# A change to a kernel

A Trainium2 kernel in raw Bass. Each change is traced through the code before it is run; then its result is given, and at the end why.

## The inputs

The reference program's inputs, by name, type and shape:

~~~text
x: float32 [32, 100, 128]
ctx_1024: float32 [32, 1444, 128]
mask_BxS2_bf1: bool [32, 1444]
g_xattn: float32 [2]
g_ffn: float32 [2]
L0_xattn_Wq1: float32 [128, 128]
L0_xattn_Wk1: float32 [128, 128]
L0_xattn_Wv1: float32 [128, 128]
L0_xattn_Wq2: float32 [128, 128]
L0_xattn_Wk2: float32 [128, 128]
L0_xattn_Wv2: float32 [128, 128]
L0_xattn_fc1_w: float32 [128, 128]
L0_xattn_fc1_b: float32 [128]
L0_xattn_fc2_w: float32 [128, 128]
L0_xattn_fc2_b: float32 [128]
L0_xattn_ln1_g: float32 [128]
L0_xattn_ln1_b: float32 [128]
L0_xattn_ln2_g: float32 [128]
L0_xattn_ln2_b: float32 [128]
L0_xattn_ln3_g: float32 [128]
L0_xattn_ln3_b: float32 [128]
L0_ffn_w_gate: float32 [512, 128]
L0_ffn_w_up: float32 [512, 128]
L0_ffn_w_down: float32 [128, 512]
L1_xattn_Wq: float32 [128, 128]
L1_xattn_bq: float32 [128]
L1_xattn_Wk: float32 [128, 128]
L1_xattn_bk: float32 [128]
L1_xattn_Wv: float32 [128, 128]
L1_xattn_bv: float32 [128]
L1_xattn_Wo: float32 [128, 128]
L1_xattn_bo: float32 [128]
L1_ffn_Wq: float32 [128, 128]
L1_ffn_bq: float32 [128]
L1_ffn_Wk: float32 [128, 128]
L1_ffn_bk: float32 [128]
L1_ffn_Wv: float32 [128, 128]
L1_ffn_bv: float32 [128]
L1_ffn_Wo: float32 [128, 128]
L1_ffn_bo: float32 [128]
L1_ffn_gW: float32 [128, 8]
L1_ffn_gb: float32 [8]
L1_ffn_W1: float32 [8, 128, 256]
L1_ffn_b1: float32 [8, 256]
L1_ffn_W2: float32 [8, 256, 128]
L1_ffn_b2: float32 [8, 128]
L1_ffn_ln1_g: float32 [128]
L1_ffn_ln1_b: float32 [128]
L1_ffn_ln2_g: float32 [128]
L1_ffn_ln2_b: float32 [128]
~~~

## The kernel

This version passes the check below. Parts that the changes do not touch are left out, as marked.

~~~python
from contextlib import ExitStack
import concourse.bass as bass
from concourse import mybir
F32 = mybir.dt.float32
F32R = mybir.dt.float32r
BF16 = mybir.dt.bfloat16
U8 = mybir.dt.uint8
U32 = mybir.dt.uint32
ALU = mybir.AluOpType
ACT = mybir.ActivationFunctionType
AX = mybir.AxisListType
D = 128
T = 100
S = 1444
BATCH = 32
GROUP = 4
GROUPS = BATCH // GROUP
TG = GROUP * T
# ... lines 19 to 21 left out
KT = -(-S // D)
REST = S - (KT - 1) * D
CHUNK = 482
SPAD = 3 * CHUNK
# ... lines 26 to 29 left out
INNER = 512
# ... lines 31 to 34 left out
ROUND = 12582912.0
# ... lines 36 to 40 left out
TILES_ROW = 6
LEFT = 32
# ... lines 43 to 47 left out
A_NORMS, A_TURNS, UNITS = 6, 5, BATCH // GROUP
C_NORMS, C_TURNS = 3, 3
# ... lines 50 to 56 left out
CCOL = {n: i for i, n in enumerate(CNAMES)}
# ... lines 58 to 70 left out
Q_PARTS = ((0, 136), (136, 132), (268, 132))
# ... lines 72 to 83 left out
moe_g_ready moe_h_ready moe_y_psum os_ready out_ready out_scaled r_used sub_ready u_ready w_ready w_stored
wo_psum x_ready xb_ready xin_ready yT_psum yT_ready y_back_psum y_ready y_scaled
""".split()
A_SIGNALS = """
# ... lines 88 to 94 stand in the diff
        def sb(name, shape, dt=F32):
            return ctx.enter_context(nc.sbuf_tensor(name, shape, dt))
        def dram(name, shape):
            return nc.dram_tensor(name, shape, F32, kind="Internal").ap()
        def places(name, count):
            return [ctx.enter_context(nc.semaphore(f"{name}{p}")) for p in range(count)]
        t = Shared()
        t.sem = {n: ctx.enter_context(nc.semaphore(n)) for n in SIGNALS}
        t.ct_loaded, t.ks_loaded = places("ct_loaded", 2), places("ks_loaded", 2)
        t.att_stored = places("att_stored", GROUP)
        t.qrow_loaded, t.mask_loaded = places("qrow_loaded", 2), places("mask_loaded", 2)
        t.psum = ctx.enter_context(nc.psum_tensor("psum", [D, 8, 512], F32))
        pen_dram = dram("pen_scratch", [BATCH, S])
        x1 = dram("x1_scratch", [T, BATCH, D])
# ... lines 109 to 119 left out
        t.tanhs = sb("tanhs", [T, 4])
        t.ones = sb("ones", [D, D])
        t.cut_row = sb("cut_row", [1, D], BF16)
        t.xbq = sb("xbq", [D, 8])
        t.carrier = sb("carrier", [1, 1])
        t.ident = t.K[:, K_ID:K_ID + D]
        t.mask16 = t.K[:, K_M16:K_M16 + HEADS]
        def w(name):
            return t.W[:, WCOL[name]:WCOL[name] + D]
        def col(name):
            return t.C[:, CCOL[name]:CCOL[name] + 1]
        def row(name):
            return t.R[:, RROW[name]:RROW[name] + D].unsqueeze(1).to_broadcast([T, GROUP, D])
        def bank(b, rows=D, cols=512, at=0):
            return t.psum[0:rows, b, at:at + cols]
        def tok_bank(b):
            return t.psum[0:T, b, :].rearrange("p (j d) -> p j d", j=GROUP)
        def ts_(j, n=T):
            return slice(j * n, (j + 1) * n)
        def linker(dve, chain):
            state = {"n": 0, "base": 0}
            def link(ins, plain=False):
                state["n"] += 1
                ins.then_inc(chain, 1)
                dve.wait_ge(chain, state["base"] + state["n"])
                if plain:
                    nc.vector.memset(t.carrier[:, :], 0.0)
            return link, state
        t.w, t.col, t.row, t.bank, t.tok_bank, t.ts_, t.linker = w, col, row, bank, tok_bank, ts_, linker
# ... lines 149 to 152 left out
def setup(nc, t, mask, wpack, cpack, rpack, kpack, b2, wgu, pen_dram):
    with ExitStack() as ctx:
        sem, wscale = t.sem, t.wscale
# ... lines 156 to 185 left out
        def _(pe):
            mm = nc.tensor.matmul
# ... lines 188 to 194 left out
        def _(dve):
            v = nc.vector
            link, state = t.linker(dve, sem["setup_chain"])
            ts = v.tensor_scalar
# ... lines 199 to 214 left out
def stage_a(nc, t, x, ctxn, ctxt, x1, h3t):
    with ExitStack() as ctx:
        def sb(name, shape, dt=F32):
            return ctx.enter_context(nc.sbuf_tensor("a_" + name, shape, dt))
        psum, K, wscale, tanhs, ident = t.psum, t.K, t.wscale, t.tanhs, t.ident
        w, col, row, bank, tok_bank = t.w, t.col, t.row, t.bank, t.tok_bank
# ... lines 221 to 223 left out
        sem = {n: nc.alloc_semaphore(name=n) for n in A_SIGNALS}
        ct_loaded, cn_loaded, x_loaded = places("a_ct_loaded", 3), places("a_cn_loaded", 3), places("a_x_loaded", UNITS)
        var, rstd_ready, shifted, normed = (places(n, A_NORMS) for n in ("a_var", "a_rstd", "a_shifted", "a_normed"))
        turned, tokT = places("a_turned", A_TURNS), places("a_tokT", A_TURNS)
        x1_stored, h3t_stored = places("x1_stored", 4), places("h3t_stored", 2)
        XIN = sb("XIN", [T, UNITS, GROUP, D])
        Y = sb("Y", [T, UNITS, GROUP, D])
        RT = sb("RT", [D, UNITS, TG])
        CT = sb("CT", [D, 3, SPAD])
        CN = sb("CN", [D, 3, KT, D])
        P = sb("P", [D, 2 * SPAD + 2 * KT * T])
        H = sb("H", [T, 3, GROUP, D])
# ... lines 236 to 242 stand in the diff
        HQT = sb("HQT", [D, 2, TG], BF16)
        AQ = sb("AQ", [T, 2, INNER])
        AQT = sb("AQT", [D, 2, TG], BF16)
# ... lines 246 to 252 left out
        sm = sb("sm", [T, 2, 12, GROUP])
        rsum = sb("rsum", [T, BATCH])
        peak = sb("peak", [T, 2, 2])
# ... lines 256 to 262 stand in the diff
        consts = sb("consts", [T, 3])
        bias2 = sb("bias2", [T, D])
        PJ = P[0:T, 0:2 * SPAD].rearrange("p (m k) -> p m k", m=2)
        PTA = P[:, 2 * SPAD:].rearrange("p (m k t) -> p m k t", m=2, k=KT)
        RT1 = P[:, 0:2 * TG].rearrange("p (m c) -> p m c", m=2)
        VS = P[0:T, 2 * TG:2 * TG + 2 * INNER].rearrange("p (m j d) -> p m j d", m=2, j=GROUP)
# ... lines 269 to 278 stand in the diff
                for step, lag in steps:
                    if 0 <= tick - lag < UNITS:
                        step(tick - lag)
        @block.sync
        def _(sp):
            def load_ctx(m):
                sp.dma_start(CT[:, m % 3, 0:S], ctxt[m]).then_inc(ct_loaded[m % 3], 16)
                sp.dma_start(CN[:, m % 3, 0:KT - 1, :],
                             ctxn[m][0:(KT - 1) * D, :].rearrange("(k p) d -> p k d", p=D)).then_inc(cn_loaded[m % 3], 16)
                sp.dma_start(CN[0:REST, m % 3, KT - 1, :], ctxn[m][(KT - 1) * D:S, :]).then_inc(cn_loaded[m % 3], 16)
            for u in range(UNITS):
                sp.dma_start(XIN[:, u, :, :], x[:, u * GROUP:(u + 1) * GROUP, :]).then_inc(x_loaded[u], 16)
            sp.wait_ge(sem["a_cleared"], 1)
            for m in range(BATCH):
                if m >= 3:
                    sp.wait_ge(sem["z2T_psum"], m - 2)
                load_ctx(m)
# ... lines 296 to 302 stand in the diff
            for place in range(4):
                sp.wait_ge(x1_stored[place], 16 * UNITS // 4)
            for place in range(2):
                sp.wait_ge(h3t_stored[place], 16 * UNITS // 2)
        @block.gpsimd
        def _(pool):
# ... lines 309 to 312 left out
            pl.tensor_tensor(bias2[:, :], t.R[:, RROW["ln2b"]:RROW["ln2b"] + D], t.R[:, RROW["fc2b"]:RROW["fc2b"] + D], ALU.add)
# ... lines 314 to 316 left out
            def rstd(k):
                def step(u):
                    pool.wait_ge(var[k], u + 1)
                    pl.tensor_tensor(rs[:, k, u % 2, :], ve[:, k, u % 2, :], half[:, :], ALU.pow).then_inc(rstd_ready[k], 1)
                    pool.wait_ge(rstd_ready[k], u + 1)
                    pl.tensor_tensor(nb[:, k, u % 2, :], vm[:, k, u % 2, :], rs[:, k, u % 2, :], ALU.mult).then_inc(shifted[k], 1)
                return step
            def gain1(u):
                pool.wait_ge(normed[1], u + 1)
                pl.tensor_tensor(Y[:, u, :, :], Y[:, u, :, :], row("ln1g"), ALU.mult).then_inc(sem["scaled1"], 1)
                pool.wait_ge(sem["scaled1"], u + 1)
                pl.tensor_tensor(Y[:, u, :, :], Y[:, u, :, :], row("ln1b"), ALU.add).then_inc(sem["y1_ready"], 1)
# ... lines 329 to 347 stand in the diff
                def step(u):
                    p = u % 2
                    act.wait_ge(shifted[k], u + 1)
                    for j in range(GROUP):
                        last = nc.scalar.activation(dst(u)[:, j, :], src(u)[:, j, :], ACT.Identity,
                                                    scale=rs[:, k, p, j:j + 1], bias=nb[:, k, p, j:j + 1])
                    last.then_inc(normed[k], 1)
                return step
            def turned0(u):
                act.wait_ge(turned[0], u + 1)
                nc.scalar.copy(HT[:, u % 2, :], bank(0, D, TG)).then_inc(tokT[0], 1)
# ... lines 359 to 361 left out
            def exponent1(u):
                p = u % 2
                act.wait_ge(sem["sm1_ready"], u + 1)
                for j in range(GROUP):
                    last = nc.scalar.activation(E1[:, p, j, :], E1[:, p, j, :], ACT.Exp, scale=DK_SCALE,
                                                bias=sm[:, p, 1, j:j + 1], accum_out=sm[:, p, 2, j:j + 1])
# ... lines 368 to 370 left out
                nc.scalar.copy(RT[:, u, :], bank(7, D, TG)).then_inc(sem["rT2_ready"], 1)
# ... lines 372 to 374 left out
                act.wait_ge(sem["v1_psum"], u + 1)
                nc.scalar.copy(VS[:, u % 2, :, :], tok_bank(2)).then_inc(sem["v1_ready"], 1)
            def weights1(u):
                act.wait_ge(sem["e1T_psum"], u + 1)
                nc.scalar.copy(E1T[:, u % 2, :], bank(5, T, TG)).then_inc(sem["e1T_ready"], 1)
# ... lines 380 to 382 left out
            def cut_row(m):
                act.wait_ge(sem["len2_ready"], m + 1)
                if m:
                    act.wait_ge(sem["s2m_psum"], m)
                nc.scalar.activation(prow[:, :], key_pos[:, :], ACT.Relu, bias=zsum[:, m % 2:m % 2 + 1]).then_inc(sem["row_ready"], 1)
            def probabilities(m):
# ... lines 389 to 396 stand in the diff
                if r == 0 and m >= 2:
                    act.wait_ge(sem["z2T_psum"], m - 1)
                if r < 2:
                    nc.scalar.copy(PTA[:, m % 2, 4 * r:4 * r + 4, :],
                                   bank(6 + r, D, TG).rearrange("p (k t) -> p k t", k=4)).then_inc(sem["pT_ready"], 1)
# ... lines 402 to 425 stand in the diff
            def turned4(u):
                act.wait_ge(turned[4], u + 1)
                if u >= 2:
                    act.wait_ge(h3t_stored[u % 2], 16 * (u // 2))
                nc.scalar.copy(HOUT[:, u % 2, :], bank(0, D, TG)).then_inc(sem["hout_ready"], 1)
            def gate(j):
                def step(u):
                    m = u * GROUP + j
                    act.wait_ge(sem["gu_psum"], m + 1)
                    act.wait_ge(sem["factors_ready"], u + 1)
                    nc.scalar.activation(EG[:, m % 8, :], bank(4 + 2 * (m % 2), T, INNER), ACT.Silu,
                                         scale=sm[:, u % 2, 6, j:j + 1]).then_inc(sem["eg_ready"], 1)
                return step
            def quantised(j):
                def step(u):
                    m = u * GROUP + j
                    act.wait_ge(sem["inner_ready"], u + 1)
                    nc.scalar.activation(AQ[:, m % 2, :], EG[:, m % 8, :], ACT.Identity, scale=sm[:, u % 2, 10, j:j + 1],
                                         bias=consts[:, 2:3]).then_inc(sem["aq_ready"], 1)
                return step
            def inner_turned(j):
                def step(u):
                    m = u * GROUP + j
                    act.wait_ge(sem["aqT_psum"], m + 1)
                    if m >= 2:
# ... lines 451 to 463 stand in the diff
            def turn(b, src, signal):
                for j in range(GROUP):
                    last = nc.tensor.transpose(bank(b, D, T, j * T), src[:, j, :], ident[0:T, 0:T])
                last.then_inc(signal, 1)
            def lengths(u):
                pe.wait_ge(sem["len1_ready"], u + 1)
                mm(bank(3 + u % 2, T, GROUP, TG), t.ones[0:1, 0:T], len1[:, u % 2, :], start=True, stop=True).then_inc(sem["len1_psum"], 1)
# ... lines 471 to 474 left out
                pe.wait_ge(sem["y1_ready"], u + 1)
                if u:
                    pe.wait_ge(sem["rT2_ready"], u)
# ... lines 478 to 481 left out
                    pe.wait_ge(sem["v1_ready"], u)
# ... lines 483 to 485 left out
                last.then_inc(sem["v1_psum"], 1)
# ... lines 487 to 499 left out
                    pe.wait_ge(sem["sm1_ready"], u - 1)
# ... lines 501 to 503 left out
            def weigh1(u):
                pe.wait_ge(sem["e1T_ready"], u + 1)
                pe.wait_ge(sem["v1_ready"], u + 1)
                if u:
                    pe.wait_ge(var[1], u)
                for j in range(GROUP):
                    last = mm(bank(6, T, D, j * D), E1T[:, u % 2, t.ts_(j)], VS[:, u % 2, j, :], start=True, stop=True)
# ... lines 511 to 597 stand in the diff
                    mm(bank(b, T), HQT[:, u % 2, t.ts_(j)], t.wq_int[:, 0:INNER], start=True, stop=True)
                    mm(bank(b + 1, T), HQT[:, u % 2, t.ts_(j)], t.wq_int[:, INNER:2 * INNER], start=True, stop=True)\
                        .then_inc(sem["gu_psum"], 1)
                return step
            def down(j):
                def step(u):
# ... lines 604 to 607 left out
                    for c in range(4):
                        x_ = nc.tensor.transpose(bank(3, D, T, c * T), AQ[:, m % 2, c * D:(c + 1) * D], ident[0:T, 0:T])
                    x_.then_inc(sem["aqT_psum"], 1)
                    if j == 0 and u:
                        pe.wait_ge(var[5], u)
                    pe.wait_ge(sem["aqT_ready"], m + 1)
                    for c in range(4):
                        x_ = mm(bank(2, T, D, j * D), AQT[:, m % 2, t.ts_(c)],
# ... lines 616 to 625 stand in the diff
            v = nc.vector
            link, state = t.linker(dve, sem["a_chain"])
            ts = v.tensor_scalar
            dve.wait_ge(sem["a_cleared"], 1)
            ts(consts[:, 0:1], wscale[0:T, 3:4], 0.5, None, ALU.mult)
            ts(consts[:, 1:2], wscale[0:T, 5:6], tanhs[:, 2:3], None, ALU.mult)
            link(v.memset(consts[:, 2:3], ROUND))
            def moments(k, u, src):
# ... lines 634 to 650 left out
            def mask_scores(u):
# ... lines 652 to 662 left out
                ts(s[:, 1, :], s[:, 0, :], -DK_SCALE, None, ALU.mult).then_inc(sem["sm1_ready"], 1)
            def residual1(u):
                p = u % 2
                dve.wait_ge(sem["z1_psum"], u + 1)
                link(v.reciprocal(sm[:, p, 2, :], sm[:, p, 2, :]))
                for j in range(GROUP):
                    last = v.scalar_tensor_tensor(out=U[:, p, j, :], in0=tok_bank(6)[:, j, :], scalar=sm[:, p, 2, j:j + 1],
                                                  in1=H[:, u % 3, j, :], op0=ALU.mult, op1=ALU.add)
# ... lines 671 to 719 stand in the diff
            def inner(j):
                def step(u):
                    m = u * GROUP + j
                    s = sm[:, u % 2, :, :]
# ... lines 724 to 729 left out
                    link(v.tensor_reduce(s[:, 8, j:j + 1], E, AX.X, ALU.max, apply_absolute_value=True))
                return step
            def scale_inner(u):
                s = sm[:, u % 2, :, :]
                link(ts(s[:, 9, :], s[:, 8, :], 1e-5, 1.0 / 127.0, ALU.max, ALU.mult))
# ... lines 735 to 750 stand in the diff
QUERY_SLOTS = (((0, 0), (1, 0), (2, 0), (3, 5)), ((4, 0), (5, 5)), ((6, 0),), ())
def main_maxima():
    used, mains = [0, 0], []
# ... lines 754 to 769 left out
    after = not last or j + 2 < GROUP
# ... lines 771 to 794 left out
def stage_b(nc, t, ctxt, mask, pen_dram, h3t, att):
    with ExitStack() as ctx:
        def sb(name, shape, dt=F32):
            return ctx.enter_context(nc.sbuf_tensor("b_" + name, shape, dt))
        sem, psum, K, W, xbq = t.sem, t.psum, t.K, t.W, t.xbq
        w, col, bank, ts_ = t.w, t.col, t.bank, t.ts_
        HT = sb("HT", [D, TG])
# ... lines 802 to 805 left out
        CT = sb("CT", [D, 2, SPAD])
# ... lines 807 to 849 left out
        def _(sp):
# ... lines 851 to 864 left out
            def stack_maxima(g, j):
                sp.wait_ge(sem["nm_ready"], g * GROUP + (j + 1))
                for r, part in enumerate((NMH, NML)):
                    rows = slice(MAX_ROW + 4 * r, MAX_ROW + 4 * r + ROW + 1, ROW)
# ... lines 869 to 910 left out
        def _(pool):
# ... lines 912 to 941 left out
            def divide(g, j):
# ... lines 943 to 952 left out
                bias = t.C[:, CCOL["xv0"]:CCOL["xv0"] + 2].unsqueeze(2).to_broadcast([D, 2, 2 * T])
# ... lines 954 to 1227 left out
        def sb(name, shape, dt=F32):
            return ctx.enter_context(nc.sbuf_tensor("c_" + name, shape, dt))
        def places(name, count):
            return [ctx.enter_context(nc.semaphore(f"{name}{p}")) for p in range(count)]
        psum, K, tanhs, ident = t.psum, t.K, t.tanhs, t.ident
        w, col, row, bank, tok_bank = t.w, t.col, t.row, t.bank, t.tok_bank
        sem = {n: ctx.enter_context(nc.semaphore(n)) for n in C_SIGNALS}
        var, rstd_ready, shifted, normed = (places(n, C_NORMS) for n in ("c_var", "c_rstd", "c_shifted", "c_normed"))
        turned, tokT = places("c_turned", C_TURNS), places("c_tokT", C_TURNS)
        loaded, stored, g_loaded = places("c_loaded", 2), places("c_stored", 2), places("c_g_loaded", 2)
        XIN = sb("XIN", [T, 2, GROUP, D])
        AIN = sb("AIN", [D, 2, TG])
        X = sb("X", [T, UNITS, GROUP, D])
        Y = sb("Y", [T, UNITS, GROUP, D])
        YT = sb("YT", [D, UNITS, TG])
        H = sb("H", [T, 3, GROUP, D])
        HT = sb("HT", [D, TG])
# ... lines 1245 to 1252 left out
        U = sb("U", [T, 2, GROUP, D])
        U2 = sb("U2", [T, 2, GROUP, D])
        U3 = sb("U3", [T, 2, GROUP, D])
# ... lines 1256 to 1262 left out
        rows = sb("rows", [T, 3, D])
        peak = sb("peak", [T, 2, 8])
# ... lines 1265 to 1267 left out
        sm = sb("sm", [T, 2, 2, GROUP])
# ... lines 1269 to 1275 left out
        SLOTS = 2 * GROUP
# ... lines 1277 to 1327 left out
            def rstd(k, u):
                pool.wait_ge(var[k], u + 1)
                pl.tensor_tensor(rs[:, k, u % 2, :], ve[:, k, u % 2, :], half[:, :], ALU.pow).then_inc(rstd_ready[k], 1)
# ... lines 1331 to 1385 left out
            def normalise(k, u, src, dst):
                p = u % 2
                act.wait_ge(shifted[k], u + 1)
                for j in range(GROUP):
                    last = nc.scalar.activation(dst[:, j, :], src[:, j, :], ACT.Identity, scale=rs[:, k, p, j:j + 1],
                                                bias=nb[:, k, p, j:j + 1])
                last.then_inc(normed[k], 1)
# ... lines 1393 to 1421 left out
            def keep(k):
                act.wait_ge(sem["fpT_psum"], k + 1)
                if k >= 2:
                    act.wait_ge(sem["fo_psum"], k - 1)
                nc.scalar.copy(PT[:, k % 2, :, :], psum[0:T, 4:6, 0:TG]).then_inc(sem["fpT_ready"], 1)
# ... lines 1427 to 1436 left out
            def turned2(u):
                act.wait_ge(turned[2], u + 1)
                nc.scalar.copy(YT[:, u, :], bank(7, D, TG)).then_inc(tokT[2], 1)
# ... lines 1440 to 1447 left out
            def rectify(n):
                u, e = divmod(n, EXPERTS)
                for f in range(2):
                    act.wait_ge(sem["moe_h_psum"], 2 * n + f + 1)
                    if f == 0 and n >= 2:
                        act.wait_ge(sem["moe_y_psum"], n - 1)
                    c = CB1 + 2 * e + f
                    nc.scalar.activation(HE[:, n % 2, f, :], bank((2 * n + f) % 4, D, TG), ACT.Relu,
                                         bias=t.C[:, c:c + 1]).then_inc(sem["moe_h_ready"], 1)
# ... lines 1457 to 1516 left out
            def turn(src, signal):
                for j in range(GROUP):
                    last = nc.tensor.transpose(bank(7, D, T, j * T), src[:, j, :], ident[0:T, 0:T])
                last.then_inc(signal, 1)
# ... lines 1521 to 1616 left out
            def outer(u):
                pe.wait_ge(tokT[1], u + 1)
                pe.wait_ge(sem["fu_ready"], min((u + 1) * GROUP + 1, BATCH))
                project(7, OT, w("fo"), sem["wo_psum"])
            def turn2(u):
                pe.wait_ge(sem["y_ready"], u + 1)
                if u + 2 < UNITS:
                    pe.wait_ge(sem["fv_ready"], u + 3)
                elif u < LAST:
                    pe.wait_ge(sem["r_used"], u + 1)
                else:
                    pe.wait_ge(sem["r_used"], UNITS)
                turn(Y[:, u], turned[2])
            def gate(u):
                pe.wait_ge(tokT[2], u + 1)
                pe.wait_ge(sem["fu_ready"], min((u + 2) * GROUP, BATCH))
                project(7, YT[:, u], t.W[:, WGATE:WGATE + EXPERTS], sem["gate_psum"], EXPERTS)
# ... lines 1634 to 1730 left out
            def moments(k, u, src):
                p = u % 2
                for j in range(GROUP):
                    last = v.bn_stats(stats_[:, k, p, j, :], src[:, j, :])
                link(last, plain=True)
                for j in range(GROUP):
                    last = v.bn_aggr(mv[:, k, p, j, :], stats_[:, k, p, j, :])
                link(last)
                ts(ve[:, k, p, :], mv[:, k, p, :, 1], EPS, None, ALU.add).then_inc(var[k], 1)
# ... lines 1740 to 1904 left out
        stack, bias = np.zeros((D, D), f), np.zeros(D, f)
# ... lines 1906 to 1914 left out
    cols = {"fc1": a["L0_xattn_fc1_b"], "xq": a["L1_xattn_bq"][row_dims], "xk": a["L1_xattn_bk"][row_dims], "xv0": bv[0].reshape(D), "xv1": bv[1].reshape(D),
            "fq": a["L1_ffn_bq"], "fk": a["L1_ffn_bk"], "fv": a["L1_ffn_bv"]}
    cpack = np.stack([cols[n] for n in CNAMES] + list(a["L1_ffn_b1"].reshape(FT, D)) + bq, axis=1)
    rows = {"ln1g": a["L0_xattn_ln1_g"], "ln1b": a["L0_xattn_ln1_b"], "ln2g": a["L0_xattn_ln2_g"], "ln2b": a["L0_xattn_ln2_b"],
            "ln3g": a["L0_xattn_ln3_g"], "ln3b": a["L0_xattn_ln3_b"], "fc2b": a["L0_xattn_fc2_b"], "xbo": a["L1_xattn_bo"],
            "fbo": a["L1_ffn_bo"], "fln1g": a["L1_ffn_ln1_g"], "fln1b": a["L1_ffn_ln1_b"],
            "fln2g": a["L1_ffn_ln2_g"], "fln2b": a["L1_ffn_ln2_b"]}
# ... lines 1922 to 1929 left out
    row = p % ROW
# ... lines 1931 to 1958 left out
~~~

## The check

Each version is built for the chip and then run in the instruction-level simulator with its race detector on. The run must end, and the outputs must be finite and agree with the reference within bounds. A version can fail by a data race, a semaphore race, a deadlock, NaN or inf, wrong values, a read of memory that it has not written, or a refusal by the build. The simulator fills memory that was never written with NaN and refuses most reads of bytes that still belong to an earlier tile.

## Change 1, to the kernel above

~~~diff
--- before.py
+++ after.py
@@ -88,7 +88,7 @@
 a_chain a_cleared a_out_ready aqT_psum aqT_ready aq_ready down_psum e1T_psum e1T_ready e1_ready e2_ready eg_ready
 f1_psum f1_ready f2_psum factors_ready gu_psum gu_used hout_ready inner_ready len1_psum len1_ready len2_ready
 max2_ready pT_psum pT_ready quant_ready r2_psum rT2_ready rT_ready r_psum row_ready s1_psum s2_psum s2m_psum scaled1
-scaled2 scaled3 sm1_ready v1_psum v1_ready y1_ready y2_ready y3_ready yb_ready z1_psum z2T_psum z2T_ready z2_psum
+scaled2 scaled3 sm1_ready v1_psum v1_ready y1_ready y2_ready y3_ready z1_psum z2T_psum z2T_ready z2_psum
 """.split()
 def build(nc, x, ctxn, ctxt, mask, wpack, cpack, rpack, kpack, w1, w2, b2, wgu, out):
     with ExitStack() as ctx:
@@ -236,7 +236,7 @@
         U = sb("U", [T, 2, GROUP, D])
         HT = sb("HT", [D, 2, TG])
         HT2 = sb("HT2", [D, 2, TG])
-        Y2 = sb("Y2", [T, 2, GROUP, D])
+        Y3 = sb("Y3", [T, 2, GROUP, D])
         YB = sb("YB", [T, 2, GROUP, D])
         UQ = sb("UQ", [T, 2, GROUP, D])
         U5 = sb("U5", [T, 2, GROUP, D])
@@ -256,7 +256,7 @@
         len1 = sb("len1", [1, 2, GROUP])
         zeros = sb("zeros", [1, 2, 4])
         zsum = sb("zsum", [1, 2])
-        nz = sb("nz", [1, 3, CHUNK], BF16)
+        nz = sb("nz", [1, 3, 512], BF16)
         prow = sb("prow", [1, SPAD], BF16)
         key_pos = sb("key_pos", [1, SPAD])
         half = sb("half", [T, GROUP])
@@ -269,10 +269,19 @@
         E1 = P[0:T, 1824:1824 + 2 * TG].rearrange("p (m j k) -> p m j k", m=2, j=GROUP)
         E1T = P[0:T, 2624:2624 + 2 * TG].rearrange("p (m c) -> p m c", m=2)
         EG = CN[0:T, :, :, :].rearrange("p a b c -> p (a b c)")[:, 0:8 * INNER].rearrange("p (m c) -> p m c", m=8)
-        flat = CT[0:T, :, :].rearrange("p a b -> p (a b)")
-        X = flat[:, 0:4 * INNER].rearrange("p (m j d) -> p m j d", m=4, j=GROUP)
-        U3 = flat[:, 4 * INNER:6 * INNER].rearrange("p (m j d) -> p m j d", m=2, j=GROUP)
-        Y3 = flat[:, 6 * INNER:8 * INNER].rearrange("p (m j d) -> p m j d", m=2, j=GROUP)
+        SLOTS = BATCH + 2 * (UNITS + 3)
+        def due(s, lag):
+            u, rest = divmod(s - lag, GROUP)
+            return u - 1 if rest == 0 and 1 <= u <= UNITS else None
+        def hop(s, rows, cols):
+            return bank(5 if s < BATCH else 1, rows, cols)
+        def hop_tokens(s):
+            return tok_bank(5 if s < BATCH else 1)
+        def chunks(m):
+            parts = [(c, 2 * (m % 2) + c, min(512, SPAD - 512 * c)) for c in range(3)]
+            return parts if m % 2 == 0 else parts[1:] + parts[:1]
+        def all_scores(m):
+            return psum[0:T, 2 * (m % 2):2 * (m % 2) + 3, :].rearrange("p b c -> p (b c)")[:, 0:SPAD]
         block = ctx.enter_context(nc.Block())
         def ticks(steps, count):
             for tick in range(count):
@@ -296,7 +305,7 @@
             for u in range(UNITS + 1):
                 if u < UNITS:
                     sp.wait_ge(sem["a_out_ready"], u + 1)
-                    sp.dma_start(x1[:, u * GROUP:(u + 1) * GROUP, :], X[:, u % 4, :, :]).then_inc(x1_stored[u % 4], 16)
+                    sp.dma_start(x1[:, u * GROUP:(u + 1) * GROUP, :], XIN[:, u, :, :]).then_inc(x1_stored[u % 4], 16)
                 if u:
                     sp.wait_ge(sem["hout_ready"], u)
                     sp.dma_start(h3t[:, (u - 1) * TG:u * TG], HOUT[:, (u - 1) % 2, :]).then_inc(h3t_stored[(u - 1) % 2], 16)
@@ -329,19 +338,30 @@
             def gain2(u):
                 p = u % 2
                 pool.wait_ge(normed[2], u + 1)
-                pl.tensor_tensor(Y2[:, p, :, :], Y2[:, p, :, :], row("ln2g"), ALU.mult).then_inc(sem["scaled2"], 1)
+                if u >= 2:
+                    pool.wait_ge(var[3], u - 1)
+                pl.tensor_tensor(Y[:, u, :, :], Y[:, u, :, :], row("ln2g"), ALU.mult).then_inc(sem["scaled2"], 1)
                 pool.wait_ge(sem["scaled2"], u + 1)
-                pl.tensor_tensor(U[:, p, :, :], Y2[:, p, :, :], row("ln2b"), ALU.add).then_inc(sem["y2_ready"], 1)
-                pl.tensor_tensor(YB[:, p, :, :], Y2[:, p, :, :], bias2[:, :].unsqueeze(1).to_broadcast([T, GROUP, D]), ALU.add)\
-                    .then_inc(sem["yb_ready"], 1)
+                pl.tensor_tensor(YB[:, p, :, :], Y[:, u, :, :], bias2[:, :].unsqueeze(1).to_broadcast([T, GROUP, D]), ALU.add)
+                pl.tensor_tensor(Y[:, u, :, :], Y[:, u, :, :], row("ln2b"), ALU.add).then_inc(sem["y2_ready"], 1)
             def gain3(u):
                 p = u % 2
                 pool.wait_ge(normed[3], u + 1)
                 pl.tensor_tensor(Y3[:, p, :, :], Y3[:, p, :, :], row("ln3g"), ALU.mult).then_inc(sem["scaled3"], 1)
                 pool.wait_ge(sem["scaled3"], u + 1)
                 pl.tensor_tensor(Y3[:, p, :, :], Y3[:, p, :, :], row("ln3b"), ALU.add).then_inc(sem["y3_ready"], 1)
+            def front(s):
+                for lag, step in ((1, rstd(2)), (6, rstd(3)), (2, gain2), (7, gain3), (8, rstd(4))):
+                    if due(s, lag) is not None:
+                        step(due(s, lag))
             ticks(((rstd(0), 0), (gain1, 3), (rstd(1), 2)), UNITS + 3)
-            ticks(((gain3, 1), (rstd(2), 0), (rstd(4), 1), (gain2, 0), (rstd(5), 3), (rstd(3), 0)), UNITS + 3)
+            for m in range(BATCH):
+                front(m)
+            for tick in range(UNITS + 3):
+                front(BATCH + 2 * tick)
+                if 2 <= tick < UNITS + 2:
+                    rstd(5)(tick - 2)
+                front(BATCH + 2 * tick + 1)
         @block.scalar
         def _(act):
             def normalise(k, src, dst):
@@ -389,8 +409,7 @@
                 act.wait_ge(sem["max2_ready"], m + 1)
                 if m >= 2:
                     act.wait_ge(sem["pT_psum"], (m - 1) * 3)
-                nc.scalar.activation(PJ[:, m % 2, :].rearrange("p (c k) -> p c k", c=3),
-                                     psum[0:T, 3 * (m % 2):3 * (m % 2) + 3, 0:CHUNK], ACT.Exp,
+                nc.scalar.activation(PJ[:, m % 2, :], all_scores(m), ACT.Exp,
                                      scale=DK_SCALE, bias=peak[:, m % 2, 1:2], accum_out=rsum[:, m:m + 1]).then_inc(sem["e2_ready"], 1)
             def keep(m, r):
                 act.wait_ge(sem["pT_psum"], m * 3 + r + 1)
@@ -402,24 +421,40 @@
                 else:
                     nc.scalar.copy(PTA[:, m % 2, 8:11, :], bank(6, D, 3 * T).rearrange("p (k t) -> p k t", k=3))
                     nc.scalar.copy(PTA[0:REST, m % 2, 11, :], bank(6, REST, T, 3 * T)).then_inc(sem["pT_ready"], 1)
+            def result(m):
+                act.wait_ge(sem["z2T_psum"], m + 1)
+                nc.scalar.copy(RT[:, m // GROUP, t.ts_(m % GROUP)], bank(7, D, T, TG)).then_inc(sem["z2T_ready"], 1)
+            def turned2(s, u):
+                act.wait_ge(turned[2], u + 1)
+                nc.scalar.copy(HT[:, u % 2, :], hop(s - 1, D, TG)).then_inc(tokT[2], 1)
+            def rectify(s, u):
+                act.wait_ge(sem["f1_psum"], u + 1)
+                nc.scalar.activation(HT2[:, u % 2, :], hop(s, D, TG), ACT.Relu, bias=col("fc1")).then_inc(sem["f1_ready"], 1)
+            def front_start(s):
+                if due(s, 4) is not None:
+                    turned2(s, due(s, 4))
+            def front_middle(s):
+                if due(s, 4) is not None:
+                    rectify(s, due(s, 4))
+                if due(s, 9) is not None:
+                    normalise(4, lambda u: XIN[:, u], lambda u: Y[:, u])(due(s, 9))
+                if due(s, 2) is not None:
+                    normalise(2, lambda u: Y[:, u], lambda u: Y[:, u])(due(s, 2))
+                if due(s, 7) is not None:
+                    normalise(3, lambda u: U[:, u % 2], lambda u: Y3[:, u % 2])(due(s, 7))
             cut_row(0)
             probabilities(0)
             for m in range(BATCH):
+                front_start(m)
                 keep(m, 0)
-                keep(m, 1)
                 if m + 1 < BATCH:
                     cut_row(m + 1)
+                keep(m, 1)
                 keep(m, 2)
-                act.wait_ge(sem["z2T_psum"], m + 1)
-                nc.scalar.copy(RT[:, m // GROUP, t.ts_(m % GROUP)], bank(7, D, T, TG)).then_inc(sem["z2T_ready"], 1)
+                front_middle(m)
                 if m + 1 < BATCH:
                     probabilities(m + 1)
-            def turned2(u):
-                act.wait_ge(turned[2], u + 1)
-                nc.scalar.copy(HT[:, u % 2, :], bank(0, D, TG)).then_inc(tokT[2], 1)
-            def rectify(u):
-                act.wait_ge(sem["f1_psum"], u + 1)
-                nc.scalar.activation(HT2[:, u % 2, :], bank(0, D, TG), ACT.Relu, bias=col("fc1")).then_inc(sem["f1_ready"], 1)
+                result(m)
             def turned3(u):
                 act.wait_ge(turned[3], u + 1)
                 nc.scalar.activation(HQT[:, u % 2, :], bank(0, D, TG), ACT.Copy, bias=-ROUND).then_inc(tokT[3], 1)
@@ -451,13 +486,30 @@
                         act.wait_ge(sem["down_psum"], m - 1)
                     nc.scalar.activation(AQT[:, m % 2, :], bank(3, D, TG), ACT.Copy, bias=-ROUND).then_inc(sem["aqT_ready"], 1)
                 return step
-            ticks(((normalise(3, lambda u: U3[:, u % 2], lambda u: Y3[:, u % 2]), 1),
-                   (quantised(0), 3), (quantised(1), 3), (inner_turned(0), 3), (quantised(2), 3), (inner_turned(1), 3),
-                   (quantised(3), 3), (inner_turned(2), 3), (turned4, 4),
-                   (normalise(2, lambda u: U[:, u % 2], lambda u: Y2[:, u % 2]), 0),
-                   (inner_turned(3), 3), (normalise(4, lambda u: X[:, u % 4], lambda u: H[:, u % 3]), 1),
-                   (gate(2), 2), (turned2, 0), (rectify, 0), (gate(3), 2), (turned3, 1), (gate(0), 1),
-                   (normalise(5, lambda u: X[:, u % 4], lambda u: U5[:, u % 2]), 3), (gate(1), 1)), UNITS + 4)
+            for tick in range(UNITS + 3):
+                s = BATCH + 2 * tick
+                def at(step, lag):
+                    if 0 <= tick - lag < UNITS:
+                        step(tick - lag)
+                front_start(s)
+                at(quantised(0), 2)
+                at(quantised(1), 2)
+                at(inner_turned(0), 2)
+                front_middle(s)
+                at(quantised(2), 2)
+                at(inner_turned(1), 2)
+                at(quantised(3), 2)
+                at(inner_turned(2), 2)
+                front_start(s + 1)
+                at(turned4, 3)
+                at(inner_turned(3), 2)
+                at(gate(2), 1)
+                front_middle(s + 1)
+                at(gate(3), 1)
+                at(turned3, 0)
+                at(gate(0), 0)
+                at(normalise(5, lambda u: XIN[:, u], lambda u: U5[:, u % 2]), 2)
+                at(gate(1), 0)
         @block.tensor
         def _(pe):
             mm = nc.tensor.matmul
@@ -511,87 +563,119 @@
                 last.then_inc(sem["z1_psum"], 1)
             ticks(((lengths, 1), (turn0, 0), (turn1, 3), (project1, 0), (rotate2, 3), (turn_weights, 1), (scores1, 0),
                    (weigh1, 1)), UNITS + 3)
-            def scores(m):
+            def score(m, part):
                 u, j = divmod(m, GROUP)
-                if m < 2:
-                    pe.wait_ge(sem["rT2_ready"], UNITS)
-                else:
-                    pe.wait_ge(sem["e2_ready"], m - 1)
-                pe.wait_ge(ct_loaded[m % 3], (m // 3 + 1) * 16)
-                for c in range(3):
-                    mm(bank(3 * (m % 2) + c, T, CHUNK), RT[:, u, t.ts_(j)], CT[:, m % 3, c * CHUNK:(c + 1) * CHUNK],
-                       start=True, stop=True).then_inc(sem["s2_psum"], 1)
+                c, b, size = chunks(m)[part]
+                if part == 0:
+                    if m < 2:
+                        pe.wait_ge(sem["rT2_ready"], UNITS)
+                    else:
+                        pe.wait_ge(sem["e2_ready"], m - 1)
+                    pe.wait_ge(ct_loaded[m % 3], (m // 3 + 1) * 16)
+                if part == 2 and m:
+                    pe.wait_ge(sem["e2_ready"], m)
+                mm(bank(b, T, size), RT[:, u, t.ts_(j)], CT[:, m % 3, 512 * c:512 * c + size],
+                   start=True, stop=True).then_inc(sem["s2_psum"], 1)
             def cut(m):
                 pe.wait_ge(sem["row_ready"], m + 1)
-                for c in range(3):
-                    last = mm(bank(3 * (m % 2) + c, T, CHUNK), t.cut_row[:, 0:T],
-                              prow[:, c * CHUNK:(c + 1) * CHUNK], start=False, stop=True, skip_group_check=True)
+                for c, b, size in chunks(m):
+                    last = mm(bank(b, T, size), t.cut_row[:, 0:T], prow[:, 512 * c:512 * c + size],
+                              start=False, stop=True, skip_group_check=True)
                 last.then_inc(sem["s2m_psum"], 1)
+            def turn_keys(m, r):
+                if r == 1 and m:
+                    pe.wait_ge(sem["z2T_ready"], m)
+                if r == 2:
+                    pe.wait_ge(sem["pT_ready"], m * 3 + 1)
+                for k in range(4 * r, 4 * r + 4):
+                    rows = D if k < KT - 1 else REST
+                    x_ = nc.tensor.transpose(bank(6 + r % 2, rows, T, (k % 4) * T), PJ[:, m % 2, k * D:k * D + rows],
+                                             ident[0:T, 0:T])
+                x_.then_inc(sem["pT_psum"], 1)
             def weigh(m, first, last):
                 for k in range(first, last):
                     rows = D if k < KT - 1 else REST
                     x_ = mm(bank(7, D, T, TG), CN[0:rows, m % 3, k, :], PTA[0:rows, m % 2, k, :],
                             start=(k == 0), stop=(k == KT - 1))
                 return x_
-            scores(0)
+            def values2(s, u):
+                pe.wait_ge(sem["z2T_ready"], (u + 1) * GROUP)
+                if u:
+                    pe.wait_ge(sem["f1_ready"], u)
+                for j in range(GROUP):
+                    last = mm(hop_tokens(s)[:, j, :], RT[:, u, t.ts_(j)], w("v2"), start=True, stop=True)
+                last.then_inc(sem["z2_psum"], 1)
+            def turn2(s, u):
+                pe.wait_ge(sem["y2_ready"], u + 1)
+                if u:
+                    pe.wait_ge(var[3], u)
+                for j in range(GROUP):
+                    last = nc.tensor.transpose(hop(s, D, TG)[:, t.ts_(j)], Y[:, u, j, :], ident[0:T, 0:T])
+                last.then_inc(turned[2], 1)
+            def hidden(s, u):
+                pe.wait_ge(tokT[2], u + 1)
+                mm(hop(s, D, TG), w("fc1"), HT[:, u % 2, :], start=True, stop=True).then_inc(sem["f1_psum"], 1)
+            def outer(s, u):
+                pe.wait_ge(sem["f1_ready"], u + 1)
+                pe.wait_ge(var[2], min(u + 2, UNITS))
+                for j in range(GROUP):
+                    last = mm(hop_tokens(s)[:, j, :], HT2[:, u % 2, t.ts_(j)], w("fc2"), start=True, stop=True)
+                last.then_inc(sem["f2_psum"], 1)
+            def first_hop(s):
+                if due(s, 4) is not None:
+                    hidden(s, due(s, 4))
+            def second_hop(s):
+                if due(s, 0) is not None:
+                    values2(s, due(s, 0))
+                if due(s, 3) is not None:
+                    turn2(s, due(s, 3))
+                if due(s, 5) is not None:
+                    outer(s, due(s, 5))
+            for part in range(3):
+                score(0, part)
             cut(0)
+            score(1, 0)
+            score(1, 1)
             for m in range(BATCH):
+                pe.wait_ge(sem["e2_ready"], m + 1)
                 if m + 1 < BATCH:
-                    scores(m + 1)
-                pe.wait_ge(sem["e2_ready"], m + 1)
-                for r in range(3):
-                    if r == 1 and m:
-                        pe.wait_ge(sem["z2T_ready"], m)
-                    if r == 2:
-                        pe.wait_ge(sem["pT_ready"], m * 3 + 1)
-                    for k in range(4 * r, 4 * r + 4):
-                        rows = D if k < KT - 1 else REST
-                        x_ = nc.tensor.transpose(bank(6 + r % 2, rows, T, (k % 4) * T), PJ[:, m % 2, k * D:k * D + rows],
-                                                 ident[0:T, 0:T])
-                    x_.then_inc(sem["pT_psum"], 1)
+                    score(m + 1, 2)
+                turn_keys(m, 0)
+                turn_keys(m, 1)
+                first_hop(m)
+                if m + 2 < BATCH:
+                    score(m + 2, 0)
+                    score(m + 2, 1)
+                turn_keys(m, 2)
+                if m + 1 < BATCH:
+                    cut(m + 1)
                 pe.wait_ge(cn_loaded[m % 3], (m // 3 + 1) * 32)
                 pe.wait_ge(sem["pT_ready"], m * 3 + 2)
                 weigh(m, 0, 8)
-                if m + 1 < BATCH:
-                    cut(m + 1)
                 pe.wait_ge(sem["pT_ready"], m * 3 + 3)
                 weigh(m, 8, KT).then_inc(sem["z2T_psum"], 1)
-            def values2(u):
-                pe.wait_ge(sem["z2T_ready"], (u + 1) * GROUP)
-                if u:
-                    pe.wait_ge(var[3], u)
-                for j in range(GROUP):
-                    last = mm(bank(1, T, D, j * D), RT[:, u, t.ts_(j)], w("v2"), start=True, stop=True)
-                last.then_inc(sem["z2_psum"], 1)
-            def turn2(u):
-                pe.wait_ge(sem["y2_ready"], u + 1)
-                if u >= 4:
-                    pe.wait_ge(sem["hout_ready"], u - 3)
-                elif u >= 2:
-                    pe.wait_ge(tokT[3], u - 1)
-                turn(0, U[:, u % 2], turned[2])
-            def hidden(u):
-                pe.wait_ge(tokT[2], u + 1)
-                mm(bank(0, D, TG), w("fc1"), HT[:, u % 2, :], start=True, stop=True).then_inc(sem["f1_psum"], 1)
-            def outer(u):
-                pe.wait_ge(sem["f1_ready"], u + 1)
-                for j in range(GROUP):
-                    last = mm(bank(1, T, D, j * D), HT2[:, u % 2, t.ts_(j)], w("fc2"), start=True, stop=True)
-                last.then_inc(sem["f2_psum"], 1)
+                second_hop(m)
             def turn3(u):
                 pe.wait_ge(sem["quant_ready"], u + 1)
-                if u + 1 < UNITS:
-                    pe.wait_ge(sem["f1_ready"], u + 2)
+                if u:
+                    pe.wait_ge(tokT[3], u)
+                if u >= 3:
+                    pe.wait_ge(sem["hout_ready"], u - 2)
                 turn(0, UQ[:, u % 2], turned[3])
             def turn4(u):
                 pe.wait_ge(normed[5], u + 1)
                 pe.wait_ge(tokT[3], min(u + 3, UNITS))
+                if u:
+                    pe.wait_ge(sem["hout_ready"], u)
                 turn(0, U5[:, u % 2], turned[4])
             def gate_up(j):
                 def step(u):
                     m = u * GROUP + j
                     if j == 0:
                         pe.wait_ge(tokT[3], u + 1)
+                    if m == 0:
+                        pe.wait_ge(tokT[2], UNITS - 1)
+                        pe.wait_ge(sem["z2T_ready"], BATCH)
                     if m >= 2:
                         pe.wait_ge(sem["gu_used"], m - 1)
                     b = 4 + 2 * (m % 2)
@@ -616,10 +700,25 @@
                                 t.wq_int[:, 2 * INNER + c * D:2 * INNER + (c + 1) * D], start=(c == 0), stop=(c == 3))
                     x_.then_inc(sem["down_psum"], 1)
                 return step
-            values2(0)
-            ticks(((turn4, 4), (down(0), 3), (down(1), 3), (down(2), 3), (down(3), 3), (gate_up(2), 2), (turn2, 0),
-                   (gate_up(3), 2), (hidden, 0), (outer, 0), (turn3, 1), (gate_up(0), 1), (gate_up(1), 1),
-                   (lambda u: values2(u), -1)), UNITS + 4)
+            for tick in range(UNITS + 3):
+                s = BATCH + 2 * tick
+                def at(step, lag):
+                    if 0 <= tick - lag < UNITS:
+                        step(tick - lag)
+                at(turn4, 3)
+                first_hop(s)
+                at(down(0), 2)
+                at(down(1), 2)
+                second_hop(s)
+                at(down(2), 2)
+                at(down(3), 2)
+                first_hop(s + 1)
+                at(gate_up(2), 1)
+                at(gate_up(3), 1)
+                second_hop(s + 1)
+                at(turn3, 0)
+                at(gate_up(0), 0)
+                at(gate_up(1), 0)
             pe.wait_ge(sem["hout_ready"], UNITS)
         @block.vector
         def _(dve):
@@ -671,49 +770,66 @@
                 link(last)
                 moments(1, u, U[:, p])
             ticks(((enter, 0), (lengths, 1), (mask_scores, 1), (residual1, 2)), UNITS + 2)
-            for m in range(BATCH):
-                b = 3 * (m % 2)
-                for c in range(3):
-                    dve.wait_ge(sem["s2_psum"], m * 3 + c + 1)
-                    last = ts(nz[:, c, :], psum[0:1, b + c, 0:CHUNK], 0.0, None, ALU.is_equal, ALU.add,
-                              accum_out=zeros[:, m % 2, c:c + 1])
-                link(last)
+            def count(m, part):
+                c, b, size = chunks(m)[part]
+                dve.wait_ge(sem["s2_psum"], 3 * m + part + 1)
+                return ts(nz[:, c, 0:size], psum[0:1, b, 0:size], 0.0, None, ALU.is_equal, ALU.add,
+                          accum_out=zeros[:, m % 2, c:c + 1])
+            def length(m):
                 v.tensor_reduce(zsum[:, m % 2:m % 2 + 1], zeros[:, m % 2, :], AX.X, ALU.add).then_inc(sem["len2_ready"], 1)
+            def top(m):
                 dve.wait_ge(sem["s2m_psum"], m + 1)
-                link(v.tensor_reduce(peak[:, m % 2, 0:1], psum[0:T, b:b + 3, 0:CHUNK], AX.XY, ALU.max))
+                link(v.tensor_reduce(peak[:, m % 2, 0:1], all_scores(m), AX.X, ALU.max))
                 ts(peak[:, m % 2, 1:2], peak[:, m % 2, 0:1], -DK_SCALE, None, ALU.mult).then_inc(sem["max2_ready"], 1)
-            def residual2(u):
-                p = u % 2
+            def residual2(s, u):
                 dve.wait_ge(sem["z2_psum"], u + 1)
                 mine = rsum[:, u * GROUP:(u + 1) * GROUP]
                 link(v.reciprocal(mine, mine))
                 for j in range(GROUP):
-                    last = v.scalar_tensor_tensor(out=U[:, p, j, :], in0=tok_bank(1)[:, j, :], scalar=mine[:, j:j + 1],
+                    last = v.scalar_tensor_tensor(out=Y[:, u, j, :], in0=hop_tokens(s - 1)[:, j, :], scalar=mine[:, j:j + 1],
                                                   in1=Y[:, u, j, :], op0=ALU.mult, op1=ALU.add)
                 link(last)
-                moments(2, u, U[:, p])
-            def residual3(u):
+                moments(2, u, Y[:, u])
+            def residual3(s, u):
                 p = u % 2
                 dve.wait_ge(sem["f2_psum"], u + 1)
-                dve.wait_ge(sem["yb_ready"], u + 1)
-                link(v.tensor_tensor(U3[:, p, :, :], tok_bank(1), YB[:, p, :, :], ALU.add))
-                moments(3, u, U3[:, p])
-            def outcome(u):
-                p = u % 4
+                dve.wait_ge(sem["y2_ready"], u + 1)
+                link(v.tensor_tensor(U[:, p, :, :], hop_tokens(s - 1), YB[:, p, :, :], ALU.add))
+                moments(3, u, U[:, p])
+            def outcome(s, u):
                 dve.wait_ge(sem["y3_ready"], u + 1)
-                if u >= 4:
-                    dve.wait_ge(x1_stored[p], 16 * (u // 4))
-                link(v.scalar_tensor_tensor(out=X[:, p, :, :], in0=Y3[:, u % 2, :, :], scalar=tanhs[:, 0:1], in1=XIN[:, u, :, :],
+                link(v.scalar_tensor_tensor(out=XIN[:, u, :, :], in0=Y3[:, u % 2, :, :], scalar=tanhs[:, 0:1], in1=XIN[:, u, :, :],
                                             op0=ALU.mult, op1=ALU.add))
-                moments(4, u, X[:, p])
+                moments(4, u, XIN[:, u])
+            def front(s):
+                for lag, step in ((8, outcome), (1, residual2), (6, residual3)):
+                    if due(s, lag) is not None:
+                        step(s, due(s, lag))
+            for part in range(3):
+                last = count(0, part)
+            link(last)
+            length(0)
+            top(0)
+            count(1, 0)
+            count(1, 1)
+            for m in range(BATCH):
+                if m + 1 < BATCH:
+                    link(count(m + 1, 2))
+                    length(m + 1)
+                front(m)
+                if m + 1 < BATCH:
+                    top(m + 1)
+                if m + 2 < BATCH:
+                    count(m + 2, 0)
+                    count(m + 2, 1)
             def quantise(u):
                 s = sm[:, u % 2, :, :]
                 dve.wait_ge(normed[4], u + 1)
-                link(v.tensor_reduce(s[:, 4, :], H[:, u % 3, :, :], AX.X, ALU.max, apply_absolute_value=True))
+                link(v.tensor_reduce(s[:, 4, :], Y[:, u, :, :], AX.X, ALU.max, apply_absolute_value=True))
                 link(ts(s[:, 4, :], s[:, 4, :], 1e-5, 1.0 / 127.0, ALU.max, ALU.mult))
                 link(v.reciprocal(s[:, 5, :], s[:, 4, :]))
                 for j in range(GROUP):
-                    last = ts(UQ[:, u % 2, j, :], H[:, u % 3, j, :], s[:, 5, j:j + 1], ROUND, ALU.mult, ALU.add)
+                    last = ts(UQ[:, u % 2, j, :], Y[:, u, j, :], s[:, 5, j:j + 1], ROUND, ALU.mult, ALU.add)
                 last.then_inc(sem["quant_ready"], 1)
                 ts(s[:, 6, :], s[:, 4, :], wscale[0:T, 3:4], None, ALU.mult)
                 ts(s[:, 7, :], s[:, 4, :], wscale[0:T, 4:5], None, ALU.mult).then_inc(sem["factors_ready"], 1)
@@ -735,16 +851,27 @@
                 ts(s[:, 11, :], s[:, 9, :], consts[:, 1:2], None, ALU.mult)
                 v.reciprocal(s[:, 10, :], s[:, 9, :]).then_inc(sem["inner_ready"], 1)
             def leave(u):
-                p = u % 4
                 dve.wait_ge(sem["down_psum"], (u + 1) * GROUP)
                 for j in range(GROUP):
-                    last = v.scalar_tensor_tensor(out=X[:, p, j, :], in0=tok_bank(2)[:, j, :], scalar=sm[:, u % 2, 11, j:j + 1],
-                                                  in1=X[:, p, j, :], op0=ALU.mult, op1=ALU.add)
+                    last = v.scalar_tensor_tensor(out=XIN[:, u, j, :], in0=tok_bank(2)[:, j, :], scalar=sm[:, u % 2, 11, j:j + 1],
+                                                  in1=XIN[:, u, j, :], op0=ALU.mult, op1=ALU.add)
                 last.then_inc(sem["a_out_ready"], 1)
                 dve.wait_ge(sem["a_out_ready"], u + 1)
-                moments(5, u, X[:, p])
-            ticks(((residual2, 0), (outcome, 1), (inner(0), 2), (inner(1), 2), (leave, 3),
-                   (quantise, 1), (inner(2), 2), (residual3, 0), (inner(3), 2), (scale_inner, 2)), UNITS + 3)
+                moments(5, u, XIN[:, u])
+            for tick in range(UNITS + 3):
+                s = BATCH + 2 * tick
+                def at(step, lag):
+                    if 0 <= tick - lag < UNITS:
+                        step(tick - lag)
+                front(s)
+                at(inner(0), 1)
+                at(inner(1), 1)
+                at(leave, 2)
+                at(quantise, 0)
+                front(s + 1)
+                at(inner(2), 1)
+                at(inner(3), 1)
+                at(scale_inner, 1)
     nc.clear_and_free_semaphores(nc.allocated_since(ours))
     nc.all_engine_barrier()
 MAIN_TILES = ((9, 2, 2), (10, 2, 2), (11, 2, 2), (0, 2, 2), (1, 2, 1), (2, 1, 2), (3, 2, 1), (4, 1, 2), (5, 2, 1), (6, 1, 2), (7, 1, 1))
~~~

### Trace

1. Hunks in order.
 - Signals: `yb_ready` goes.
 - Buffers: `Y2` becomes `Y3` at the same shape, and `nz` grows from 482 to 512 columns (180 bytes). The CT aliases `X`, `U3`, `Y3` go. Helpers `due`, `hop`, `chunks`, `all_scores` come in.
 - Sync: x1 is stored from `XIN`.
 - Pool: `gain2` works in place on `Y`, YB has no signal of its own, and front steps run per slot.
 - Scalar: exp reads `all_scores`, `result` moves behind the next exp, and front steps interleave.
 - Tensor: scores are split into parts over banks 0..4, hops use bank 5 (bank 1 in the tail), and there are new waits in `turn3`, `turn4`, `gate_up`.
 - Vector: `count`/`length`/`top`, residuals in `Y`, `U`, `XIN`, `quantise` on `Y`, tail ticks one shorter in lag.

2. Slots. `due(s, lag)` gives unit u at s = 4(u+1)+lag. Unit 0: values2 4, residual2 5, gain2 6, turn2 7, turned2/hidden/rectify 8, outer 9, residual3 10, normalise3/gain3 11, outcome 12, normalise4 13. Unit 7 ends at 41, and the tail covers 32..53, so every unit runs every step once.

3. Score shapes. SPAD = 1446 gives chunks 512, 512, 422. Even m uses banks 0,1,2; odd m uses 3,4, then 2 as the last part. `all_scores` spans three adjacent banks and stops at 1024+422, so nothing stale is read. Each matmul stays in one 2 KiB bank. `s2_psum` rises in the order 3m+part, which `count` waits for.

4. Is bank 2 overwritten while m-1 still uses it? `if part == 2 and m: pe.wait_ge(sem["e2_ready"], m)` means exp(m-1) has finished, and that exp follows top(m-1). Parts 0 and 1 wait for `e2_ready` m-1, so exp(m-2) is done. For m=0,1 `rT2_ready` 8 covers the first phase.

5. Do accumulate bits survive until `cut`? After score(m+1,2) the intervening starts are score(m+2,0/1) on the other parity's two banks, and transposes on 6 and 7. No start touches m+1's banks before cut(m+1), so it adds, as the Trainium skill's page on PSUM describes for set bits.

6. Counts. count(m+2,0/1) writes `zeros[:, m%2]`; length(m) read it long before on the same queue, with links between. length(m+1) follows `link(count(m+1, 2))`, and the two earlier counts precede that one on the Vector queue. `zsum[(m+1)%2]` was read by cut_row(m-1), finished before exp(m), which score(m+1,2) waited for. `peak` follows the same chain.

7. Main loop, deadlock at m=9 (residue 1). Tensor: e2 10, score(10,2), turn_keys(9,0), then `z2T_ready` 9, from result(8), which Scalar runs after exp(9). Scalar: keep(9,0), cut_row(10), which needs len2 11 from count(10,2), already written. cut(10) then lets top(10) run after DVE front(9), which needs only `z2_psum` 2 from second_hop(8). Tensor's outer(0) waits `var[2]` 2, from residual2(1) in that same front(9). Scalar's `front_middle(m)` needs Pool values of slot m-1, or `f1_psum` of first_hop(m), which comes before weigh. Pool's gain2 at slot m waits for Scalar slot m; turn2 needs it at m+1. No cycle closes. Context: score(m+2) needs load m+2, released by `z2T_psum` m, already signalled in iteration m-1.

8. Hop bank 5, can a producer overwrite unread data? Order on Tensor: hidden(u-1), values2(u), outer(u-1), turn2(u), hidden(u). values2 waits `f1_ready` u; outer(u-1) waits `var[2]` u+1, after residual2(u)'s reads; turn2(u) waits `var[3]` u, after residual3(u-1); hidden(u) waits `tokT[2]`. Every reader is passed.

9. Boundary at 32. turn2(6) at s=31 uses bank 5, and turned2 at 32 reads `hop(s - 1)` = bank 5. hidden(6) at 32 writes bank 1 and rectify reads `hop(s)` = bank 1. values2(7) at 32 and residual2(7) at 33 both use bank 1. Bank 1's former users finished, since Tensor passed e2 32. gate_up at m=0 takes banks 4 and 5: it waits `tokT[2]` 7, exactly turned2(6). Banks 6 and 7 for m=1: `z2T_ready` 32, and keep(31,2) preceded weigh(31).

10. Buffers on Pool. YB has no increment; `y2_ready` sits on the next Pool instruction, over the same 100 partitions. Could YB still be unwritten, or its read of `Y` be overtaken? The Trainium skill's page on GPSIMD says each core finishes its share of one instruction before the next, and that the hazard is reading partitions written by another core. Both instructions give a core its same partitions, and completion needs all cores, so `dve.wait_ge(sem["y2_ready"], u + 1)` covers YB. YB reuse: gain2(u) waits `var[3]` u-1, after residual3(u-2).

11. `Y`: residual2 writes in place over y1, normalise2 and gain2 follow `shifted` and `normed`, turn2 waits `y2_ready`. normalise4 overwrites at 4u+13, and Scalar already waited `turned[2]` in turned2(u). quantise waits `normed[4]`.

12. `U[p]`: residual3(u) against normalise3(u-2). f2 of u needs rectify(u) at slot 4u+8, behind normalise3(u-2) at 4u+3 on Scalar. `Y3[p]`: normalise3(u) needs `var[3]` u+1, behind outcome(u-2) on Vector. HT and HT2 are rewritten only after Tensor signals later than their readers. Norm scratch per k has two slots, and the same chains put Scalar's read of u-2 first. `XIN` has one place per unit, so dropping the `x1_stored` wait leaves no reuse; the store waits `a_out_ready`.

13. Tail. Tick 0: hidden(6), values2(7), outer(6) with `var[2]` 8 from DVE front(33), turn3(0) after quantise(0). Tick 1: gate_up(2),(3) need `gu_used` 1 and 2 from inner(0),(1), which Vector does before quantise(1). turn2(7) needs gain2(7), after Scalar front_middle(34), which precedes gate(2). Tick 2: hidden(7) precedes down(0), so rectify(7) does not block inner_turned(1). leave(0) gets `down_psum` 4 in the same tick.
 Bank 0: turn4(0) at tick 3 waits `tokT[3]` 3, and turn3(3) waits `hout_ready` 1 from turned4(0) in tick 3. Last tick 10 runs turn4(7) and turned4(7). Pool's rstd(5) covers ticks 2..9.

14. EG over CN: gate writes only after `gu_psum`, behind all weighs on Tensor. CT has no alias any more, so no late load can meet it. Lines within moments, inner and down that are left out are unchanged and take the new sources as arguments. Operands stay legal: Pool touches no PSUM, and each Vector op has at most one PSUM input.

15. Forecast: no fault found. The riskiest new access is bank 2 shared by adjacent batches, closed by the part-2 wait on `e2_ready`; next is bank 5 handed to gate_up, closed by `pe.wait_ge(tokT[2], UNITS - 1)`. Some doubt stays for left-out lines and the unsignalled YB write. The version should pass.

Verdict before the run: it passes the check (chance of passing: 83 in 100).

### Result

The version passed the check. It also gave the right result on a Trainium2 chip.

## Why change 1 passed

A near version failed with a data race:

~~~text
PsumBankConflict: PSUM bank conflict (core 0): DVE READ(psum) and the earlier PE WRITE(psum) both use PSUM bank 3, partitions 0-31, and nothing orders them: the earlier instruction is PE instruction #226 and engine DVE is only synchronized with PE instructions through #225.
Prior Instruction I-2153 :  PE Matmult wait:S[a_ct_loaded1]>=16 out=[dt.float32@psum_set+1536:[[4096, 100], [1, 512]]] in=[dt.float32@a_CT_set+1958:[[4338, 128], [1, 512]], dt.float32@a_RT_set+100:[[3200, 128], [1, 100]]] start_tensor_calc=True stop_tensor_calc=True tile_size=(128, 128) tile_position=(0, 0)  update:S[s2_psum]++1
[cut]
~~~

From that version to this one:

~~~diff
--- before.py
+++ after.py
@@ -773,5 +773,5 @@
             def count(m, part):
                 c, b, size = chunks(m)[part]
-                dve.wait_ge(sem["s2_psum"], m * 3 - (m > 0) + part + 1 if part < 2 else 3 * m + 3 + 2 * (0 < m < BATCH - 1))
+                dve.wait_ge(sem["s2_psum"], 3 * m + part + 1)
                 return ts(nz[:, c, 0:size], psum[0:1, b, 0:size], 0.0, None, ALU.is_equal, ALU.add,
                           accum_out=zeros[:, m % 2, c:c + 1])
~~~

The easiest place to break is the semaphore value in `count`. The scores are now issued in pieces: `score(0, part)` three times, then `score(1, 0)` and `score(1, 1)`, and in each trip `score(m + 1, 2)`, `score(m + 2, 0)`, `score(m + 2, 1)`. Each increments `s2_psum` by one, so the order is still batch by batch. Part `part` of batch m brings the semaphore to 3m + part + 1, the value in `dve.wait_ge(sem["s2_psum"], 3 * m + part + 1)`.

The near version differs only in that wait. For m = 1, part 0 its expression gives 3 - 1 + 0 + 1 = 3, although the fourth score is needed. By `chunks`, that part is chunk 1 in bank 3. The message fits: the prior matmul writes `psum_set+1536` (3 × 512) and reads `a_CT_set+1958` (1446 + 512) and `a_RT_set+100`, so it is `score(1, 0)`. Vector is synchronized through #225, one short of #226. The reader is likely `count(1, 0)`, as the message names only a DVE read of `psum`.

The deciding rule comes from the message and the Trainium skill's page on PSUM: two engines on one bank and quadrant must be ordered.

The trace in hindsight. Step 3 decided it: "`s2_psum` rises in the order 3m+part, which `count` waits for" is the line the near version lacked, though step 15 ranked the sharing of bank 2 higher.

Two details are false. Step 14 says that `moments`, `inner` and `down` take the new sources as arguments, but only `moments(k, u, src)` takes a source; the printed lines of the other two name no buffer that the change moved, so no harm follows. Step 5 says "the intervening starts are score(m+2,0/1) on the other parity's two banks, and transposes on 6 and 7"; `first_hop(m)` can also issue `hidden` there, a start on bank 5. Bank 5 is none of m+1's banks, so the closing holds.

The result settles for this kernel the doubt over the YB write without its own signal, and the left-out bodies that step 14 relied on.

To carry over. When matmuls that share one counting semaphore are split and reissued in a new order, list the increments in issue order and recompute each reader's wait for the first batches, including the prologue. A wait one too low, where nothing else orders the two, lets the reader meet the writer in the same PSUM bank.
